# A change to a kernel

A Trainium2 kernel in Tile. Each change is traced through the code before it is run; then its result is given, and at the end why.

## The inputs

From the reference program:

~~~python
kernel_name = 'mk_seq_preln_d1_jaxref_r8_7dd5a8'
~~~

The reference program's inputs, by name, type and shape:

~~~text
L0_attn_x: float32 [8, 512, 128]
L0_attn_A: float32 [128, 128]
L0_attn_B: float32 [128, 128]
L0_attn_C: float32 [128, 128]
L0_attn_gamma: float32 [128]
L0_attn_beta: float32 [128]
L0_ffn_Wqkv: float32 [6, 128, 3072]
L0_ffn_q_scale: float32 [6, 64]
L0_ffn_k_scale: float32 [6, 64]
L0_ffn_Wo: float32 [6, 1024, 128]
L0_ffn_ln_g: float32 [6, 128]
L0_ffn_ln_b: float32 [6, 128]
L0_ffn_W1: float32 [6, 128, 682]
L0_ffn_b1: float32 [6, 682]
L0_ffn_W2: float32 [6, 341, 128]
L0_ffn_b2: float32 [6, 128]
~~~

## The kernel

This version passes the check below. Parts that the changes do not touch are left out, as marked.

~~~python
from contextlib import ExitStack
import concourse.bass as bass
import concourse.tile as tile
from concourse import mybir
from concourse._compat import with_exitstack
F32 = mybir.dt.float32
BF16 = mybir.dt.bfloat16
AF = mybir.ActivationFunctionType
ALU = mybir.AluOpType
AX = mybir.AxisListType
PSUM = bass.MemoryType.PSUM
B, S, D = 8, 512, 128
P = 128
DEPTH = 6
HEADS = 16
DH = 64
WINDOW = 32
INNER = HEADS * DH
DI = 341
KC = [(0, 128), (128, 128), (256, 85)]
EPS = 1e-5
QK_SCALE = 8.0
NEG = -1.0e30
NPAIR = HEADS // 2
GP = 4
NG = NPAIR // GP
QB = 32
KB = QB + WINDOW
NT = S // P
NBLK = S // QB
BT = P // QB
VW = DH + 1
QU = DH // 2
NU = 4
# ... lines 35 to 40 stand in the diff
    ctx: ExitStack,
    tc: tile.TileContext,
    x: bass.AP,
    abc_t: bass.AP,
    gamma: bass.AP,
    beta: bass.AP,
# ... lines 47 to 57 left out
):
    nc = tc.nc
    const = ctx.enter_context(tc.tile_pool(name="const", bufs=1))
    state = ctx.enter_context(tc.tile_pool(name="state", bufs=1))
    wpool = ctx.enter_context(tc.tile_pool(name="weights", bufs=1))
    ident = const.tile([P, P], F32, name="ident")
    nc.sync.dma_start(ident, eye)
    dram = ctx.enter_context(
# ... lines 66 to 83 stand in the diff
    nc.scalar.dma_start(rope_sb, rope)
    mask_sb = const.tile([P, 2, GP, KB], BF16, name="mask_sb")
    nc.scalar.dma_start(mask_sb, mask)
    ident_b = const.tile([P, P], BF16, name="ident_b")
    nc.vector.tensor_copy(ident_b, ident)
# ... lines 89 to 104 stand in the diff
    sel_sb = const.tile([P, QU], F32, name="sel_sb")
# ... lines 106 to 113 stand in the diff
    nc.vector.memset(ones_d, 1.0 / D)
    xT = state.tile([P, B, S], F32, name="xT")
    def load_qk(l, g):
        w = wpool.tile([P, NU, 2, P], F32, tag=f"wqk{g}", name=f"wqk{l}_{g}")
        c = g * NU * 2 * P
        nc.sync.dma_start(
            w.rearrange("p u h c -> p (u h c)"), w_qkv[l, :, c : c + NU * 2 * P]
# ... lines 121 to 131 left out
    def load_ffn_weights(l):
        w1 = wpool.tile([P, 2 * DI], F32, tag="w1", name=f"w1_{l}")
        nc.sync.dma_start(w1, w_1[l])
        w2 = wpool.tile([P, 3, D], F32, tag="w2", name=f"w2_{l}")
        nc.sync.dma_start(
            w2[:, :2, :], w_2[l, : 2 * P, :].rearrange("(c p) d -> p c d", p=P)
# ... lines 138 to 260 stand in the diff
                for t in range(NT):
# ... lines 262 to 267 stand in the diff
                    for i in "xay"
                )
                if inside:
                    self.y = nt[:, :, :, 4:8]
                nc.vector.tensor_scalar(self.x, nt[:, :, :, :4], floor, None, op)
            def solve(self):
# ... lines 274 to 277 left out
                for k in range(3):
                    nc.vector.scalar_tensor_tensor(a, x, -0.5, y, ALU.mult, ALU.mult)
                    nc.vector.tensor_mul(a, a, y)
                    nc.vector.scalar_tensor_tensor(
                        y if k < 2 else rk[:, :, :, :4], a, 1.5, y, ALU.add, ALU.mult
                    )
        def norms_by_row(nm):
            kt = mm(f"kt_{nm}")
            for t in range(NT):
                nc.tensor.transpose(
                    kt[:, t * P : (t + 1) * P],
# ... lines 289 to 304 stand in the diff
                sq = tmp.tile([P, 2, S], F32, tag="sq", name=f"sq_{nm}", bufs=4)
                t = tmp.tile([P, 2, S], F32, tag="t", name=f"t_{nm}", bufs=4)
                raw = mm(f"rawa_{nm}")
# ... lines 308 to 322 stand in the diff
                nm = f"{self.nm}_{c}"
                raw = mm(f"rawb_{nm}")
# ... lines 325 to 339 stand in the diff
                for half in range(2):
                    for c in range(NU):
                        nc.tensor.matmul(
                            nsq[c * QU : (c + 1) * QU, :],
                            sel_sb,
                            self.sqs[c][:, half, :],
                            start=(half == 0),
# ... lines 347 to 382 stand in the diff
                for j in range(2):
                    k0 = (4 * k + 2 * j + 1) * QB
                    for par in range(2):
                        nc.tensor.matmul(
                            ps[par * KB : (par + 1) * KB, j],
                            self.xs[:, k0 : k0 + KB],
                            self.wv[:, par * GP * DH : (par + 1) * GP * DH],
                            start=True,
# ... lines 391 to 396 stand in the diff
                )
            def between(self, m):
                w = 8 * m
                up = min(w + 9, NBLK)
                for r0 in range(0, P, KB):
                    lo, hi = slice(r0, r0 + QB), slice(r0 + QB, r0 + KB)
                    nc.sync.dma_start(
                        self.v[hi, w : w + 7 : 2], self.v[lo, w + 1 : w + 8 : 2]
                    )
                    nc.sync.dma_start(
                        self.v[lo, w + 2 : up : 2], self.v[hi, w + 1 : up - 1 : 2]
                    )
            def mask(self, t):
                sct = scp.tile([P, 2, S], F32, tag="sc", name=f"sc_{self.nm}_{t}")
                self.sc = sct[:, :, : GP * KB].rearrange("p a (i k) -> p a i k", k=KB)
                for blk in range(2):
                    for par in range(2):
                        rows = slice(par * DH, (par + 1) * DH)
# ... lines 415 to 421 stand in the diff
                        )
            def scores(self, t, pairs):
                for i in pairs:
                    for blk in range(BT):
# ... lines 426 to 439 stand in the diff
                nc.vector.reduce_max(mx, self.sc, AX.X)
                self.e = ep.tile([P, GP, 2, KB], F32, tag="e", name=f"e_{nm}")
                nc.vector.tensor_sub(
                    self.e.rearrange("p i a k -> p a i k"),
                    self.sc,
                    mx.unsqueeze(3).to_broadcast([P, 2, GP, KB]),
                )
            def exps(self):
                nc.scalar.activation(self.e, self.e, AF.Exp, scale=QK_SCALE)
            def turn(self, t):
                nm = f"{self.nm}_{t}"
                tp = accp.tile([P, GP, P], F32, tag="acc", name=f"tp_{nm}")
                for i in range(GP):
# ... lines 453 to 458 stand in the diff
                if pairs[0] == 0:
                    self.avs = [
                        accp.tile(
                            [P, GP, P], F32, tag="acc", name=f"av_{self.nm}_{t}_{par}"
# ... lines 463 to 465 left out
                for i in pairs:
                    for blk in range(BT):
                        for par, av in enumerate(self.avs):
                            rows = slice(par * KB, (par + 1) * KB)
                            nc.tensor.matmul(
                                av[blk * QB : (blk + 1) * QB, i, :VW],
                                self.eT[rows, i, blk * QB : (blk + 1) * QB],
                                self.v[rows, BT * t + blk, i, :],
                                start=True,
# ... lines 475 to 484 stand in the diff
                    nc.vector.reciprocal(rc, av[:, :, DH])
                    nc.vector.tensor_mul(
                        self.ao[t][:, :, par, :],
                        av[:, :, :DH],
                        rc.unsqueeze(2).to_broadcast([P, GP, DH]),
                    )
            def turn_back(self, t):
                if t == 0:
                    self.aoT = aop.tile([P, GP, S], F32, tag="ao", name=f"aoT_{self.nm}")
                at = accp.tile([P, GP, P], F32, tag="acc", name=f"at_{self.nm}_{t}")
                for i in range(GP):
# ... lines 496 to 501 stand in the diff
                for c in range(GP):
                    nc.tensor.matmul(
                        self.yp,
                        wo[:, self.g * GP + c, :],
                        self.aoT[:, c, :],
# ... lines 507 to 514 stand in the diff
                self.w1, self.w2 = ws
            def pair(self, tag, bufs, nm, j):
                return tmp.tile(
                    [P, 2, S], F32, tag=tag, name=f"{nm}_{self.nm}_{j}", bufs=bufs
                )
            def shift(self):
                self.ctr = []
                for j in range(0, GP, 2):
                    xs = self.pair("xf", 2, "xf", j)
                    b = self.b0 + j
                    nc.vector.memset(xs[D // 2 :, :, 0:1], 0.0)
                    nc.sync.dma_start(xs[: D // 2], xT[: D // 2, b : b + 2, :])
                    nc.sync.dma_start(
                        xs[D // 2 :, :, 1:], xT[D // 2 :, b : b + 2, : S - 1]
                    )
                    self.ctr += [xs[:, i, :] for i in range(2)]
# ... lines 531 to 554 left out
            def biases(self):
                bp = mm(f"bp_{self.nm}")
                for h in range(2):
                    for k, (k0, kn) in enumerate(KC):
                        nc.tensor.matmul(
                            bp[:kn, 3 * h + k : 3 * h + k + 1],
                            self.w1[:, h * DI + k0 : h * DI + k0 + kn],
                            par_sb[:, self.l, 5:6],
                            start=True,
                            stop=True,
                            skip_group_check=True,
                        )
                self.b1 = small.tile([P, 6], F32, tag="b1", name=f"b1_{self.nm}", bufs=1)
                nc.vector.tensor_copy(self.b1, par_sb[:, self.l, 7:13])
                for h in range(2):
                    for k, (k0, kn) in enumerate(KC):
                        c = slice(3 * h + k, 3 * h + k + 1)
                        nc.vector.tensor_add(self.b1[:kn, c], bp[:kn, c], self.b1[:kn, c])
# ... lines 573 to 614 left out
                gl = tmp.tile([P, S], F32, tag="bs", name=f"gl_{nm}")
# ... lines 616 to 624 left out
            def output(self, j, prs):
                b = self.b0 + j
                yp = accp.tile([P, S], F32, tag="acc", name=f"yf_{self.nm}_{j}")
                for k, (k0, kn) in enumerate(KC):
                    nc.tensor.matmul(
                        yp,
                        self.w2[:kn, k, :],
                        prs[j, k - k % 2][:kn, k % 2, :],
                        start=(k == 0),
                        stop=(k == len(KC) - 1),
                    )
                nc.vector.scalar_tensor_tensor(
                    xT[:, b, :],
                    yp,
                    par_sb[:, self.l, 6:7],
                    xT[:, b, :],
# ... lines 641 to 658 stand in the diff
            if n + 2 < len(todo):
                if t == 1 or n + 2 not in groups:
                    begin(n + 2)
                two = groups.get(n + 2)
            last, lt = (cur, t - 1) if t > 0 else (old, NT - 1)
            back, bt = (cur, t - 2) if t > 1 else (old, NT - 2 + t)
            fill = [[] for _ in range(5)]
            if one and t == 0:
                fill[0] = [one.sums]
                fill[1] = [one.norms, lambda: one.values(0), lambda: one.inv.solve()]
                fill[2] = [lambda: one.values(1), lambda: one.between(0)]
                fill[3] = [lambda: one.values(2)]
            if feed and t == 0:
                fill[4] = fill[2] + fill[3]
                fill[2] = [lambda: feed.centre((0, 1))]
# ... lines 674 to 680 stand in the diff
            if old and t == 1:
                fill[3] = [lambda: old.project(wo)]
            if two and t >= 2:
                u = 2 * t - 4
                fill[0] = [lambda: two.unit_a(u)]
                fill[1] = [lambda: two.unit_b(u)]
                fill[2] = [lambda: two.unit_a(u + 1)]
                fill[3] = [lambda: two.unit_b(u + 1)]
            if one and t == 3:
                fill[4] = [lambda: one.values(3), lambda: one.between(1)]
            if feed and t == 1:
                fill[4] = [feed.norms_back]
            if feed and t == 2:
                fill[4] = fill[2] + fill[3]
                fill[3] = fill[1]
                fill[2] = fill[0]
# ... lines 697 to 705 stand in the diff
            if cur:
                cur.mask(t)
                cur.scores(t, (0, 1))
            run(1)
            if cur:
                cur.scores(t, (2, 3))
# ... lines 712 to 714 left out
                feed.apply()
            if cur:
                cur.less_max(t)
            if feed and t == 1:
# ... lines 719 to 727 stand in the diff
                one.finish(1)
                if not feed:
                    one.finish(2)
                    one.finish(3)
# ... lines 732 to 739 left out
            if old and t == 1:
                old.add()
            if one and t == 3 and renew(n + 1):
                l, _, g = todo[n + 1]
                wv[g] = load_v(l + 1, g)
# ... lines 745 to 772 stand in the diff
            feed.shift()
            feed.centre(range(GP))
            feed.sums()
            feed.norms()
# ... lines 777 to 779 left out
        for b in range(B):
            tp = mm(f"otp_{b}")
# ... lines 782 to 785 left out
            xr = tmp.tile([P, NT, D], F32, tag="sq", name=f"xr_{b}", bufs=4)
# ... lines 787 to 790 left out
def _constants():
# ... lines 792 to 794 left out
    half = np.arange(0, DH, 2, dtype=f)
# ... lines 796 to 800 left out
    scale = base[None, :] ** power[:, None]
# ... lines 802 to 804 left out
    rope = np.stack([np.stack([np.tile(a.T, (4, 1)) for a in t], 1) for t in tabs], 1)
    rope = rope.astype(f)
# ... lines 807 to 809 left out
    first = band & ((r >= QB) | (c >= WINDOW))
# ... lines 811 to 831 left out
    qk = w[:, :, : 2 * INNER].reshape(DEPTH, D, 2, NG, 2, 4, 2, QU)
    qk = qk.transpose(0, 1, 3, 2, 4, 6, 5, 7).reshape(DEPTH, D, 2 * INNER)
# ... lines 834 to 836 left out
    b1 = col(i["L0_ffn_b1"])
    for base in (0, DI):
        for k0, kn in KC:
# ... lines 840 to 871 left out
~~~

## The check

Each version is built for the chip and then run in the instruction-level simulator with its race detector on. The run must end, and the outputs must be finite and agree with the reference within bounds. A version can fail by a data race, a semaphore race, a deadlock, NaN or inf, wrong values, a read of memory that it has not written, or a refusal by the build. The simulator fills memory that was never written with NaN and refuses most reads of bytes that still belong to an earlier tile. Tile gives a tile its slot at its first write; tiles of one tag take their slots in the order in which the code first writes them, while other ready work may be reordered; a deadlock over slots is found when the kernel is built. The race detector takes semaphore waits and drains, with what follows from them, as order. Queue order serves between TensorE's matmuls and transposes, except in the row-tile case below; on another engine it does not order a compute instruction's write after an earlier compute instruction's read, whatever the distance. It also counts as data races, when nothing orders them, two engines on one PSUM bank and 32-partition quadrant, reads included; two matmuls from different row tiles of one tiling mode into one bank and quadrant; and two Pool instructions in which different Q7 cores both read or both write the same 16 partitions, the cores being counted from each operand's start partition. A wait on an engine's compute instruction covers its earlier compute instructions. Most reads of SBUF or PSUM bytes last written under another tensor's name are refused, padding included.

## Change 1, to the kernel above

~~~diff
--- before.py
+++ after.py
@@ -35,6 +35,8 @@
 RSQRT_SEED = float(0x5F3759DF)
 I32 = mybir.dt.int32
 TB = 64
+PACE = 0.5
+KT = WINDOW + P
 PL = 13
 @with_exitstack
 def mk_seq_preln_kernel(
@@ -66,18 +68,10 @@
         tc.tile_pool(name="dram", bufs=1, space=bass.MemoryType.DRAM)
     )
     x1_d = dram.tile([P, NT, B, D], F32, name="x1_d")
-    s1x = tc.tile_pool(name="s1x", bufs=1)
-    s1p = s1x.__enter__()
-    x1 = s1p.tile([P, NT, B, D], F32, name="x1")
-    for c in range(S // P):
-        nc.sync.dma_start(
-            x1[:, c], x[:, c * P : (c + 1) * P, :].rearrange("b p d -> p b d")
-        )
-    abc = s1p.tile([P, 3, P], F32, name="abc")
-    nc.sync.dma_start(abc, abc_t)
-    gb = s1p.tile([P, 2, D], F32, name="gb")
-    nc.scalar.dma_start(gb[:, 0, :], gamma.partition_broadcast(P))
-    nc.scalar.dma_start(gb[:, 1, :], beta.partition_broadcast(P))
+    xn_d = dram.tile([P, NT, B, D], F32, name="xn_d")
+    xnT_d = dram.tile([P, NT, P, B], F32, name="xnT_d")
+    kh_d = dram.tile([4, P, GP, NT, WINDOW], F32, name="kh_d")
+    vh_d = dram.tile([4, 2, QB, NT, GP, VW], F32, name="vh_d")
     par_sb = const.tile([P, DEPTH, PL], F32, name="par_sb")
     nc.scalar.dma_start(par_sb, params)
     rope_sb = const.tile([P, 2, 3, S], F32, name="rope_sb")
@@ -89,16 +83,16 @@
     vbufs = []
     for i in range(2):
         vb = const.tile([P, NBLK, GP, VW], F32, name=f"vbuf{i}")
-        nc.gpsimd.memset(vb[:, 0], 0.0)
+        nc.gpsimd.memset(vb, 0.0)
         nc.gpsimd.memset(vb[:, :, :, DH:], 1.0)
         vbufs.append(vb)
     xbufs, kbufs = [], []
     for i in range(2):
         xb_ = const.tile([P, WINDOW + S], F32, name=f"xbuf{i}")
-        nc.gpsimd.memset(xb_[:, : WINDOW + 1], 0.0)
+        nc.gpsimd.memset(xb_, 0.0)
         xbufs.append(xb_)
-        kb_ = const.tile([P, GP, WINDOW + S], F32, name=f"kbuf{i}")
-        nc.gpsimd.memset(kb_[:, :, :WINDOW], 0.0)
+        kb_ = const.tile([P, GP, NT, KT], F32, name=f"kbuf{i}")
+        nc.gpsimd.memset(kb_[:, :, :, :WINDOW], 0.0)
         kbufs.append(kb_)
     rk = const.tile([P, NT, NU, QU], F32, name="rk")
     nc.gpsimd.memset(rk, 0.0)
@@ -106,8 +100,6 @@
     nc.scalar.dma_start(sel_sb, sel)
     selt_sb = const.tile([P, P], F32, name="selt_sb")
     nc.scalar.dma_start(selt_sb, sel_t)
-    epsb = const.tile([P, 1], F32, name="epsb")
-    nc.vector.memset(epsb, EPS)
     centre_sb = const.tile([P, P], F32, name="centre_sb")
     nc.vector.tensor_scalar_sub(centre_sb, ident, 1.0 / D)
     ones_d = const.tile([P, QU], F32, name="ones_d")
@@ -138,123 +130,216 @@
         )
         nc.sync.dma_start(w2[: DI - 2 * P, 2, :], w_2[l, 2 * P :, :])
         return w1, w2
+    s1w = wpool.tile([P, 2 * DI], F32, tag="w1", name="s1w")
+    abc = s1w[:, : 3 * P].rearrange("p (i c) -> p i c", i=3)
+    nc.sync.dma_start(abc, abc_t)
+    gb = s1w[:, 3 * P : 5 * P].rearrange("p (i c) -> p i c", i=2)
+    nc.scalar.dma_start(gb[:, 0, :], gamma.partition_broadcast(P))
+    nc.scalar.dma_start(gb[:, 1, :], beta.partition_broadcast(P))
     wqk = [load_qk(0, g) for g in range(NG)]
     wv = [load_v(0, g) for g in range(NG)]
     wo = load_wo(0)
-    ffn_w = load_ffn_weights(0)
-    with tc.tile_pool(name="s1", bufs=1) as s1, tc.tile_pool(
-        name="s1w", bufs=3
-    ) as s1w, tc.tile_pool(name="s1ps", bufs=2, space=PSUM) as s1ps:
-        def layernorm(dst, src, nm):
-            mv = s1w.tile([P, B, 2], F32, tag="mv", name=f"mv_{nm}")
-            for b in range(B):
-                st = s1w.tile([P, 6], F32, tag="st", name=f"st_{nm}_{b}", bufs=6)
-                nc.vector.bn_stats(st, src[:, b, :])
-                nc.vector.bn_aggr(mv[:, b, :], st)
-            sd = s1w.tile([P, B], F32, tag="sd", name=f"sd_{nm}")
-            nc.scalar.activation(sd, mv[:, :, 1], AF.Sqrt, bias=epsb)
-            rs = s1w.tile([P, B], F32, tag="rs", name=f"rs_{nm}")
-            nc.vector.reciprocal(rs, sd)
-            for b in range(B):
+    with tc.tile_pool(name="qk", bufs=2) as qkp, tc.tile_pool(
+        name="ao", bufs=1
+    ) as aop, tc.tile_pool(name="tmp", bufs=2) as tmp, tc.tile_pool(
+        name="e", bufs=1
+    ) as ep, tc.tile_pool(name="small", bufs=4) as small, tc.tile_pool(
+        name="rec", bufs=1
+    ) as recp, tc.tile_pool(name="acc", bufs=2, space=PSUM) as accp, tc.tile_pool(
+        name="sc", bufs=1, space=PSUM
+    ) as scp, ExitStack() as mms:
+        recs = ExitStack()
+        mmp = recs.enter_context(tc.tile_pool(name="mm3", bufs=3, space=PSUM))
+        xbp = recs.enter_context(tc.tile_pool(name="xb", bufs=1, space=PSUM))
+        def mm(nm):
+            return mmp.tile([P, S], F32, tag="mm", name=nm)
+        class Recurrence:
+            def __init__(self):
+                self.t, self.work, self.posted = 0, 0.0, 0
+                self.pieces, self.held = [], False
+                self.edge = recp.tile([P, B, NT], F32, name="edge")
+                self.hT = recp.tile([P, P, B], F32, name="hT")
+                self.xnT = {}
+            def load(self, c, src, nm, tag, bufs):
+                o = tmp.tile([P, B, D], F32, tag=tag, name=f"{nm}_{c}", bufs=bufs)
+                nc.sync.dma_start(o, src)
+                return o
+            def x_of(self, c):
+                return x[:, c * P : (c + 1) * P, :].rearrange("b p d -> p b d")
+            def stats(self, src, nm, bs=range(B)):
+                if bs[0] == 0:
+                    self.mv = small.tile([P, B, 2], F32, tag="mv", name=f"mv_{nm}", bufs=1)
+                mv = self.mv
+                for b in bs:
+                    st = small.tile([P, 6], F32, tag="st", name=f"st_{nm}_{b}", bufs=4)
+                    nc.vector.bn_stats(st, src[:, b, :])
+                    nc.vector.bn_aggr(mv[:, b, :], st)
+            def rsqrt(self, nm):
+                x_, y, a = (
+                    small.tile([P, B], F32, tag=f"r{i}", name=f"{i}_{nm}", bufs=1)
+                    for i in "xya"
+                )
+                nc.vector.tensor_scalar_add(x_, self.mv[:, :, 1], EPS)
                 nc.vector.tensor_scalar(
-                    dst[:, b, :],
-                    src[:, b, :],
-                    mv[:, b, 0:1],
-                    rs[:, b : b + 1],
-                    ALU.subtract,
-                    ALU.mult,
-                )
-        def to_feature_major(src, put, nm):
-            for q in range(B // 4):
-                tp = s1ps.tile([P, 4, P], F32, tag="tp", name=f"tp_{nm}_{q}")
+                    y.bitcast(I32), x_.bitcast(I32), -0.5, RSQRT_SEED, ALU.mult, ALU.add
+                )
+                for _ in range(3):
+                    nc.vector.scalar_tensor_tensor(a, x_, -0.5, y, ALU.mult, ALU.mult)
+                    nc.vector.tensor_mul(a, a, y)
+                    nc.vector.scalar_tensor_tensor(y, a, 1.5, y, ALU.add, ALU.mult)
+                self.rs = y
+            def normalise(self, dst, src, bs=range(B)):
+                for b in bs:
+                    nc.vector.tensor_scalar(
+                        dst[:, b, :],
+                        src[:, b, :],
+                        self.mv[:, b, 0:1],
+                        self.rs[:, b : b + 1],
+                        ALU.subtract,
+                        ALU.mult,
+                    )
+            def turned(self, src, nm, q):
+                tp = mm(f"rt_{nm}_{q}")
                 for j in range(4):
-                    nc.tensor.transpose(tp[:, j, :], src[:, 4 * q + j, :], ident)
-                put(q, tp)
-        xn = s1.tile([P, S // P, B, D], F32, name="xn")
-        xnT = s1.tile([P, S, B], F32, name="xnT")
-        hT = s1.tile([P, S, B], F32, name="hT")
-        for c in range(S // P):
-            layernorm(xn[:, c], x1[:, c], f"a{c}")
-            def put(q, tp, c=c):
-                nc.vector.tensor_copy(
-                    xnT[:, c * P : (c + 1) * P, 4 * q : 4 * q + 4].rearrange(
-                        "p t b -> p b t"
-                    ),
-                    tp,
-                )
-            to_feature_major(xn[:, c], put, f"a{c}")
-        def project(k):
-            xb = s1ps.tile([P, TB, B], F32, tag="xb", name=f"xb_{k}")
-            nc.tensor.matmul(
-                xb.rearrange("p t b -> p (t b)"),
-                abc[:, 1, :],
-                xnT[:, k * TB : (k + 1) * TB, :].rearrange("p t b -> p (t b)"),
-                start=True,
-                stop=True,
-            )
-            return xb
-        xb = project(0)
-        for k in range(S // TB):
-            nxt = project(k + 1) if k + 1 < S // TB else None
-            for tl in range(TB):
-                t = k * TB + tl
+                    nc.tensor.transpose(
+                        tp[:, j * P : (j + 1) * P], src[:, 4 * q + j, :], ident
+                    )
+                return tp.rearrange("p (b t) -> p b t", b=4)
+            def first(self, c):
+                nm = f"a{c}"
+                xc = self.load(c, self.x_of(c), "xc", "t", 4)
+                xn = tmp.tile([P, B, D], F32, tag="sq", name=f"xn_{c}", bufs=4)
+                if c:
+                    xnT = tmp.tile([P, P, B], F32, tag="u", name=f"xnT_{c}")
+                else:
+                    xnT = self.xnT[0] = recp.tile([P, P, B], F32, tag="xnT", name="xnT_0")
+                def a():
+                    self.stats(xc, nm)
+                def b():
+                    self.rsqrt(nm)
+                    self.normalise(xn, xc)
+                    nc.sync.dma_start(xn_d[:, c], xn)
+                def d():
+                    for q in range(B // 4):
+                        nc.vector.tensor_copy(
+                            xnT[:, :, 4 * q : 4 * q + 4].rearrange("p t b -> p b t"),
+                            self.turned(xn, nm, q),
+                        )
+                    if c:
+                        nc.sync.dma_start(xnT_d[:, c], xnT)
+                return [a, b, d]
+            def step(self):
+                t = self.t
+                c, tl = divmod(t, P)
+                k = tl % TB
+                if k == 0:
+                    self.xb = xbp.tile([P, TB, B], F32, tag="xb", name=f"xb_{t}")
+                    nc.tensor.matmul(
+                        self.xb.rearrange("p t b -> p (t b)"),
+                        abc[:, 1, :],
+                        self.xnT[c][:, tl : tl + TB, :].rearrange("p t b -> p (t b)"),
+                        start=True,
+                        stop=True,
+                    )
+                    if tl and c + 1 < NT:
+                        self.xnT[c + 1] = recp.tile(
+                            [P, P, B], F32, tag="xnT", name=f"xnT_{c + 1}"
+                        )
+                        nc.sync.dma_start(self.xnT[c + 1], xnT_d[:, c + 1])
                 if t > 0:
                     nc.tensor.matmul(
-                        xb[:, tl, :],
+                        self.xb[:, k, :],
                         abc[:, 0, :],
-                        hT[:, t - 1, :],
+                        self.hT[:, (t - 1) % P, :],
                         start=False,
                         stop=True,
                         skip_group_check=True,
                     )
-                nc.scalar.activation(hT[:, t, :], xb[:, tl, :], AF.Tanh)
-            xb = nxt
-        for c in range(S // P):
-            o = s1w.tile([P, B, D], F32, tag="o", name=f"o_{c}")
-            for q in range(B // 4):
-                yp = s1ps.tile([P, 4, D], F32, tag="yp", name=f"yp_{c}_{q}")
+                nc.scalar.activation(self.hT[:, tl, :], self.xb[:, k, :], AF.Tanh)
+                self.t, self.work = t + 1, 0.0
+                if tl == P - TB // 2:
+                    self.o = self.load(c, xn_d[:, c], "o", "xf", 2)
+                    self.x1 = self.load(c, self.x_of(c), "x1", "xf", 2)
+                if tl == P - 1:
+                    self.queue(c)
+                    self.held = True
+            def output(self, c, o, q):
+                yp = mm(f"yp_{c}_{q}")
                 for j in range(4):
                     nc.tensor.matmul(
-                        yp[:, j, :],
-                        hT[:, c * P : (c + 1) * P, 4 * q + j],
+                        yp[:, j * D : (j + 1) * D],
+                        self.hT[:, :, 4 * q + j],
                         abc[:, 2, :],
                         start=True,
                         stop=True,
-                    )
-                nc.vector.tensor_add(
-                    o[:, 4 * q : 4 * q + 4, :], yp, xn[:, c, 4 * q : 4 * q + 4, :]
-                )
-            layernorm(o, o, f"b{c}")
-            nc.gpsimd.tensor_mul(
-                o, o, gb[:, 0, :].unsqueeze(1).to_broadcast([P, B, D])
-            )
-            nc.gpsimd.tensor_add(
-                o, o, gb[:, 1, :].unsqueeze(1).to_broadcast([P, B, D])
-            )
-            nc.gpsimd.tensor_add(x1[:, c], x1[:, c], o)
-            nc.sync.dma_start(x1_d[:, c], x1[:, c])
-            x2 = s1w.tile([P, B, D], F32, tag="o", name=f"x2_{c}")
-            layernorm(x2, x1[:, c], f"c{c}")
-            def put2(q, tp, c=c):
-                nc.scalar.copy(xT[:, 4 * q : 4 * q + 4, c * P : (c + 1) * P], tp)
-            to_feature_major(x2, put2, f"c{c}")
-    s1x.__exit__(None, None, None)
-    with tc.tile_pool(name="qk", bufs=2) as qkp, tc.tile_pool(
-        name="ao", bufs=2
-    ) as aop, tc.tile_pool(name="tmp", bufs=2) as tmp, tc.tile_pool(
-        name="e", bufs=1
-    ) as ep, tc.tile_pool(name="small", bufs=4) as small, tc.tile_pool(
-        name="mm", bufs=4, space=PSUM
-    ) as mmp, tc.tile_pool(name="acc", bufs=2, space=PSUM) as accp, tc.tile_pool(
-        name="sc", bufs=1, space=PSUM
-    ) as scp:
-        def mm(nm):
-            return mmp.tile([P, S], F32, tag="mm", name=nm)
-        def shifted(b):
-            xs = xbufs[b % 2]
+                        skip_group_check=True,
+                    )
+                oq = o[:, 4 * q : 4 * q + 4, :]
+                nc.vector.tensor_add(oq, yp.rearrange("p (b d) -> p b d", b=4), oq)
+                if q:
+                    self.held = False
+            def queue(self, c):
+                o, x1 = self.o, self.x1
+                def scale(bs):
+                    g, b = (
+                        gb[:, i : i + 1, :].to_broadcast([P, B // 2, D]) for i in range(2)
+                    )
+                    nc.vector.tensor_mul(o[:, bs, :], o[:, bs, :], g)
+                    nc.vector.tensor_add(o[:, bs, :], o[:, bs, :], b)
+                def add():
+                    nc.vector.tensor_add(x1, x1, o)
+                    nc.sync.dma_start(x1_d[:, c], x1)
+                def turn(q):
+                    tp = self.turned(o, f"c{c}", q)
+                    sq = slice(4 * q, 4 * q + 4)
+                    nc.scalar.copy(xT[:, sq, c * P : (c + 1) * P], tp)
+                    nc.scalar.copy(self.edge[D // 2 :, sq, c], tp[D // 2 :, :, P - 1])
+                    if q:
+                        self.posted = c + 1
+                def norm(dst, src, nm):
+                    for b in range(0, B, 2):
+                        yield lambda b=b: self.stats(src, nm, (b, b + 1)), False
+                    yield lambda: self.rsqrt(nm), False
+                    for b in range(0, B, 4):
+                        yield lambda b=b: self.normalise(dst, src, range(b, b + 4)), False
+                self.pieces = [(lambda q=q: self.output(c, o, q), True) for q in range(2)]
+                self.pieces += norm(o, o, f"b{c}")
+                self.pieces += [(lambda: scale(slice(0, 4)), False)]
+                self.pieces += [(lambda: scale(slice(4, 8)), False), (add, False)]
+                self.pieces += norm(o, x1, f"c{c}")
+                self.pieces += [(lambda q=q: turn(q), True) for q in range(2)]
+            def piece(self, bank=True):
+                if self.pieces and (bank or not self.pieces[0][1]):
+                    self.pieces.pop(0)[0]()
+            def tick(self, us):
+                self.work += us
+                late = self.t % P == P - TB // 2 and self.pieces
+                if self.t < S and self.work >= PACE and not self.held and not late:
+                    self.step()
+            def need(self, c):
+                while self.posted <= c:
+                    if self.pieces:
+                        self.piece()
+                    else:
+                        self.step()
+        rec = Recurrence()
+        def shifted(b, buf):
+            xs = xbufs[buf]
             nc.sync.dma_start(xs[: D // 2, WINDOW:], xT[: D // 2, b, :])
             nc.sync.dma_start(xs[D // 2 :, WINDOW + 1 :], xT[D // 2 :, b, : S - 1])
             return xs
+        def shifted_chunk(c, h, buf):
+            xs = xbufs[buf][:, WINDOW:].rearrange("p (s k) -> p s k", k=P)
+            b, t = h * GP, c * P
+            nc.sync.dma_start(xs[: D // 2], xT[: D // 2, b : b + GP, t : t + P])
+            nc.sync.dma_start(
+                xs[D // 2 :, :, 1:], xT[D // 2 :, b : b + GP, t : t + P - 1]
+            )
+            if c:
+                nc.vector.tensor_copy(
+                    xs[D // 2 :, :, 0], rec.edge[D // 2 :, b : b + GP, c - 1]
+                )
+            return xbufs[buf]
         class Norms:
             def __init__(self, ns, op, floor, nm, inside):
                 nt = mm(f"nt_{nm}")
@@ -262,6 +347,7 @@
                     nc.tensor.transpose(
                         nt[:, t * P : (t + 1) * P], ns[:, t * P : (t + 1) * P], ident
                     )
+                rec.tick(0.6)
                 nt = nt.rearrange("p (t c j) -> p t c j", c=NU, j=QU)
                 self.x, self.a, self.y = (
                     small.tile([P, NT, NU, 4], F32, tag=f"n{i}", name=f"{i}_{nm}", bufs=2)
@@ -289,16 +375,38 @@
                     rk[:, t].rearrange("p c j -> p (c j)"),
                     ident,
                 )
+            rec.tick(0.6)
             kn = tmp.tile([P, S], F32, tag="ns", name=f"kn_{nm}")
             nc.scalar.copy(kn, kt)
             return kn
         class Group:
             def __init__(self, n, l, b, g, xs):
                 self.l, self.b, self.g, self.xs = l, b, g, xs
-                self.nm = f"{l}_{b}_{g}"
+                self.n, self.nm = n, f"{l}_{b}_{g}"
                 self.wqk, self.wv = wqk[g], wv[g]
                 self.v, self.kT = vbufs[n % 2], kbufs[n % 2]
                 self.sqs, self.ts, self.ao = {}, {}, {}
+            def rope(self, isk, i):
+                return rope_sb[:, isk, i : i + 2, :]
+            def wide(self, t):
+                return t
+            def twice(self, a):
+                return a.unsqueeze(1).to_broadcast([P, 2, S])
+            def keys(self):
+                kT = self.kT.rearrange("p i s k -> p i (s k)")
+                return kT[:, :, WINDOW : WINDOW + S]
+            def key_rows(self, t, blk):
+                kT = self.kT.rearrange("p i s k -> p i (s k)")
+                k0 = t * P + blk * QB
+                return kT[:, :, k0 : k0 + KB]
+            def first(self, t):
+                return t == 0
+            def out(self):
+                return xT[:, self.b, :]
+            def turn_halves(self, t, raw, scale, isk):
+                nc.vector.scalar_tensor_tensor(
+                    t, self.twice(raw), scale, self.rope(isk, 1), ALU.mult, ALU.mult
+                )
             def unit_a(self, c):
                 isk = c // 2
                 nm = f"{self.nm}_{c}"
@@ -308,15 +416,9 @@
                 nc.tensor.matmul(
                     raw, self.wqk[:, c, 0], self.xs[:, WINDOW:], start=True, stop=True
                 )
+                rec.tick(0.9)
                 nc.scalar.activation(sq[:, 0], raw, AF.Square)
-                nc.vector.scalar_tensor_tensor(
-                    t,
-                    raw.unsqueeze(1).to_broadcast([P, 2, S]),
-                    par_sb[:, self.l, 2 * isk : 2 * isk + 1],
-                    rope_sb[:, isk, 1:3, :],
-                    ALU.mult,
-                    ALU.mult,
-                )
+                self.turn_halves(t, raw, par_sb[:, self.l, 2 * isk : 2 * isk + 1], isk)
                 self.sqs[c], self.ts[c] = sq, t
             def unit_b(self, c):
                 isk = c // 2
@@ -325,15 +427,14 @@
                 nc.tensor.matmul(
                     raw, self.wqk[:, c, 1], self.xs[:, WINDOW:], start=True, stop=True
                 )
+                rec.tick(0.9)
                 nc.scalar.activation(self.sqs[c][:, 1], raw, AF.Square)
                 bs = tmp.tile([P, S], F32, tag="bs", name=f"bs_{nm}")
                 nc.scalar.activation(
                     bs, raw, AF.Copy, scale=par_sb[:, self.l, 2 * isk + 1 : 2 * isk + 2]
                 )
                 u = tmp.tile([P, 2, S], F32, tag="u", name=f"u_{nm}")
-                nc.gpsimd.tensor_mul(
-                    u, rope_sb[:, isk, 0:2, :], bs.unsqueeze(1).to_broadcast([P, 2, S])
-                )
+                nc.gpsimd.tensor_mul(self.wide(u), self.rope(isk, 0), self.twice(bs))
                 nc.gpsimd.tensor_add(self.ts[c], self.ts[c], u)
             def sums(self):
                 nsq = mm(f"nsq_{self.nm}")
@@ -347,36 +448,40 @@
                             stop=(half == 1),
                             skip_group_check=True,
                         )
+                    rec.tick(0.93)
                 self.ns = tmp.tile([P, S], F32, tag="ns", name=f"ns_{self.nm}")
                 nc.scalar.copy(self.ns, nsq)
             def norms(self):
                 self.inv = Norms(self.ns, ALU.max, 1e-24, self.nm, True)
             def norms_back(self):
                 self.kn = norms_by_row(self.nm)
-            def spread(self):
+            def spread(self, cs):
                 nm = self.nm
-                self.qT = qkp.tile([P, GP, S], F32, tag="qT", name=f"qT_{nm}")
-                self.bcs = []
-                for c in range(NU):
-                    bc = mm(f"bc_{nm}_{c}")
+                if cs[0] == 0:
+                    self.qT = qkp.tile([P, GP, S], F32, tag="qT", name=f"qT_{nm}")
+                    self.bcs = {}
+                for c in cs:
+                    self.bcs[c] = mm(f"bc_{nm}_{c}")
                     rows = slice(c * QU, (c + 1) * QU)
                     nc.tensor.matmul(
-                        bc, selt_sb[rows], self.kn[rows], start=True, stop=True
-                    )
-                    self.bcs.append(bc)
+                        self.bcs[c], selt_sb[rows], self.kn[rows], start=True, stop=True
+                    )
+                    rec.tick(0.25)
             def finish(self, c):
                 isk, hg = divmod(c, 2)
                 t = self.ts[c]
                 nc.vector.tensor_mul(
                     t, t, self.bcs[c].unsqueeze(1).to_broadcast([P, 2, S])
                 )
-                dst = self.kT[:, :, WINDOW:] if isk else self.qT
+                dst = self.keys() if isk else self.qT
                 for pi in range(2):
                     for half in range(2):
-                        nc.sync.dma_start(
-                            dst[half::2, 2 * hg + pi, :],
-                            t[pi * DH : (pi + 1) * DH, half, :],
-                        )
+                        src = t[pi * DH : (pi + 1) * DH, half, :]
+                        if isk:
+                            src = self.as_keys(src)
+                        nc.sync.dma_start(dst[half::2, 2 * hg + pi], src)
+            def as_keys(self, a):
+                return a
             def values(self, k):
                 pst = mm(f"vps_{self.nm}_{k}")
                 ps = pst.rearrange("p (j c) -> p j c", j=2)
@@ -391,6 +496,7 @@
                             stop=True,
                             skip_group_check=True,
                         )
+                    rec.tick(0.5)
                 nc.scalar.copy(
                     self.v[:, 4 * k + 1 : 4 * k + 4 : 2, :, :DH],
                     ps.rearrange("p j (i d) -> p j i d", d=DH),
@@ -415,7 +521,7 @@
                         nc.tensor.matmul(
                             self.sc[blk * DH : (blk + 1) * DH, par],
                             ident_b[rows, rows],
-                            mask_sb[rows, min(2 * t + blk, 1)],
+                            mask_sb[rows, 0 if blk == 0 and self.first(t) else 1],
                             start=True,
                             stop=False,
                             skip_group_check=True,
@@ -426,14 +532,16 @@
                         for par in range(2):
                             rows = slice(par * DH, (par + 1) * DH)
                             q0 = t * P + blk * QB
+                            kT = self.key_rows(t, blk)
                             nc.tensor.matmul(
                                 self.sc[blk * QB : (blk + 1) * QB, par, i, :],
                                 self.qT[rows, i, q0 : q0 + QB],
-                                self.kT[rows, i, q0 : q0 + KB],
+                                kT[rows, i, :],
                                 start=False,
                                 stop=True,
                                 skip_group_check=True,
                             )
+                rec.tick(0.4)
             def less_max(self, t):
                 nm = f"{self.nm}_{t}"
                 mx = small.tile([P, 2, GP], F32, tag="mx", name=f"mx_{nm}")
@@ -453,6 +561,7 @@
                     nc.tensor.transpose(
                         tp[:, i, :], self.e[:, i].rearrange("p a k -> p (a k)"), ident
                     )
+                rec.tick(0.5)
                 self.eT = ep.tile([P, GP, P], F32, tag="eT", name=f"eT_{nm}")
                 nc.scalar.copy(self.eT, tp)
             def average(self, t, pairs):
@@ -475,10 +584,11 @@
                                 stop=True,
                                 skip_group_check=True,
                             )
+                rec.tick(0.4)
             def divide(self, t):
                 nm = f"{self.nm}_{t}"
                 self.ao[t] = ep.tile(
-                    [P, GP, 2, DH], F32, tag="ao", name=f"ao_{nm}", bufs=2
+                    [P, GP, 2, DH], F32, tag="ao", name=f"ao_{nm}", bufs=1
                 )
                 for par, av in enumerate(self.avs):
                     rc = small.tile([P, GP], F32, tag="rc", name=f"rc_{nm}_{par}")
@@ -496,6 +606,7 @@
                     nc.tensor.transpose(
                         at[:, i, :], self.ao[t][:, i].rearrange("p a d -> p (a d)"), ident
                     )
+                rec.tick(0.5)
                 nc.scalar.copy(self.aoT[:, :, t * P : (t + 1) * P], at)
             def project(self, wo):
                 self.yp = mm(f"yo_{self.nm}")
@@ -507,8 +618,69 @@
                         start=(c == 0),
                         stop=(c == GP - 1),
                     )
+                    rec.tick(0.86)
             def add(self):
-                nc.vector.tensor_add(xT[:, self.b, :], self.yp, xT[:, self.b, :])
+                out = self.out()
+                nc.vector.tensor_add(out, self.as_keys(self.yp), out)
+        class ChunkGroup(Group):
+            def __init__(self, n, c, h, g, xs):
+                super().__init__(n, 0, f"c{c}h{h}", g, xs)
+                self.c, self.h = c, h
+                self.place = 2 * h + g
+            def rope(self, isk, i):
+                r = rope_sb[:, isk, i : i + 2, self.c * P : (self.c + 1) * P]
+                return r.unsqueeze(2).to_broadcast([P, 2, NT, P])
+            def wide(self, t):
+                return t.rearrange("p h (s k) -> p h s k", k=P)
+            def twice(self, a):
+                return self.as_keys(a).unsqueeze(1).to_broadcast([P, 2, NT, P])
+            def as_keys(self, a):
+                return a.rearrange("p (s k) -> p s k", k=P)
+            def turn_halves(self, t, raw, scale, isk):
+                for half in range(2):
+                    nc.vector.scalar_tensor_tensor(
+                        self.as_keys(t[:, half]),
+                        self.as_keys(raw),
+                        scale,
+                        self.rope(isk, 1)[:, half],
+                        ALU.mult,
+                        ALU.mult,
+                    )
+            def keys(self):
+                return self.kT[:, :, :, WINDOW:]
+            def key_rows(self, t, blk):
+                return self.kT[:, :, t, blk * QB : blk * QB + KB]
+            def first(self, t):
+                return self.c == 0
+            def out(self):
+                b = self.h * GP
+                return xT[:, b : b + GP, self.c * P : (self.c + 1) * P]
+            def finish(self, c):
+                super().finish(c)
+                if c == 3 and self.c:
+                    nc.sync.dma_start(self.kT[:, :, :, :WINDOW], kh_d[self.place])
+            def between(self, m):
+                w = 8 * m
+                for j, r0 in enumerate(range(0, P, KB)):
+                    lo, hi = slice(r0, r0 + QB), slice(r0 + QB, r0 + KB)
+                    nc.sync.dma_start(
+                        self.v[hi, w : w + 7 : 2], self.v[lo, w + 1 : w + 8 : 2]
+                    )
+                    nc.sync.dma_start(
+                        self.v[lo, w + 2 : w + 7 : 4], self.v[hi, w + 1 : w + 6 : 4]
+                    )
+                    if self.c:
+                        nc.sync.dma_start(
+                            self.v[lo, w : w + 5 : 4],
+                            vh_d[self.place, j, :, 2 * m : 2 * m + 2],
+                        )
+            def keep(self):
+                if self.c + 1 < NT:
+                    nc.sync.dma_start(kh_d[self.place], self.kT[:, :, :, P:])
+                    for j, r0 in enumerate(range(0, P, KB)):
+                        nc.sync.dma_start(
+                            vh_d[self.place, j], self.v[r0 + QB : r0 + KB, 3::4]
+                        )
         class Feed:
             def __init__(self, l, b0, ws):
                 self.l, self.b0, self.nm = l, b0, f"{l}_{b0}"
@@ -641,18 +813,31 @@
                     ALU.add,
                     ALU.add,
                 )
-        todo = [(l, b, g) for l in range(DEPTH) for b in range(B) for g in range(NG)]
+        parts = [(0, 0), (0, 1), (1, 0), (1, 1), (2, 0), (3, 0), (2, 1), (3, 1)]
+        todo = [(0, part, g) for part in parts for g in range(NG)]
+        todo += [(l, b, g) for l in range(1, DEPTH) for b in range(B) for g in range(NG)]
+        GL = B * NG
+        NREC = 9
         groups = {}
         xs = None
         def begin(n):
             nonlocal xs
             l, b, g = todo[n]
+            buf = (n // 2) % 2
+            if l == 0:
+                c, h = b
+                if g == 0:
+                    rec.need(c)
+                    xs = shifted_chunk(c, h, buf)
+                groups[n] = ChunkGroup(n, c, h, g, xs)
+                return
+            if n < GL + 4 and g == 0:
+                nc.vector.memset(xbufs[buf][D // 2 :, WINDOW : WINDOW + 1], 0.0)
             if g == 0:
-                xs = shifted(b)
+                xs = shifted(b, buf)
             groups[n] = Group(n, l, b, g, xs)
         def renew(n):
-            l, b, g = todo[n]
-            return b == B - 1 and l + 1 < DEPTH
+            return n % GL >= GL - 2 and n + 2 < len(todo)
         def slot(n, t, feed=None):
             cur, one, two = groups.get(n), groups.get(n + 1), None
             old = groups.get(n - 1)
@@ -674,7 +859,10 @@
                 fill[3] = [lambda: feed.centre((2, 3))]
             if one and t == 1:
                 fill[0] = [one.norms_back]
-                fill[1] = [one.spread, lambda: one.finish(0)]
+                fill[1] = [lambda: one.spread(range(4)), lambda: one.finish(0)]
+                if n < NREC:
+                    fill[1] = [lambda: one.spread((0, 1, 2)), lambda: one.finish(0)]
+                    fill[2] = [lambda: one.spread((3,))]
             if feed and t == 1:
                 fill[0] += [feed.sums]
                 fill[1] = [feed.norms] + fill[1]
@@ -697,9 +885,14 @@
                 fill[0], fill[1] = [], [lambda: one.values(3), lambda: one.between(1)]
             if feed and t == 3:
                 fill[4] = []
+            until = rec.t + 11
             def run(k):
                 for f in fill[k]:
                     f()
+                if t != 1 or k == 0:
+                    rec.piece()
+                elif k < 4:
+                    rec.piece(False)
             run(0)
             if last:
                 last.turn(lt)
@@ -719,9 +912,11 @@
                 feed.inv.solve()
             if back:
                 back.turn_back(bt)
-            if cur:
+            if cur and n >= NREC:
                 cur.exps()
             run(2)
+            if cur and n < NREC:
+                cur.exps()
             if last:
                 last.average(lt, (0, 1))
             if one and t == 1:
@@ -745,28 +940,51 @@
             if two and t == 3 and renew(n + 2):
                 l, _, g = todo[n + 2]
                 wqk[g] = load_qk(l + 1, g)
+            if one and t == 3 and one.l == 0:
+                one.keep()
+            while rec.t < min(until, S) and not rec.held:
+                rec.step()
         with tc.manual_schedule():
+            ahead = rec.first(0)
+            for f in ahead:
+                f()
+            ahead = [f for c in range(1, NT) for f in rec.first(c)]
+            while rec.t < P:
+                if rec.t % 8 == 7 and ahead:
+                    ahead.pop(0)()
+                rec.step()
+            for _ in range(2):
+                rec.piece()
+            while rec.posted == 0:
+                rec.piece()
+                rec.step()
             for t in (2, 3):
                 slot(-2, t)
             feed = soon = None
             for n in range(-1, len(todo) + 1):
-                l, b, g = todo[n + 1] if n + 1 < len(todo) else (0, 0, 0)
+                m, l = n % GL, n // GL
+                if n == NREC:
+                    rec.need(NT - 1)
+                    recs.close()
+                    mmp = mms.enter_context(tc.tile_pool(name="mm", bufs=4, space=PSUM))
+                    ffn_w = load_ffn_weights(0)
                 for t in range(NT):
-                    if t == 3 and g == 1 and b == GP:
-                        soon = Feed(l, 0, ffn_w)
-                        soon.biases()
-                        biases = soon.b1
-                        soon.shift()
-                    if t == 3 and g == 1 and b == 0 and l > 0:
-                        soon = Feed(l - 1, GP, ffn_w)
-                        soon.b1 = biases
-                        soon.shift()
+                    if t == 3 and n < len(todo) - 1:
+                        if n == 12 or (m == 8 and l > 0):
+                            soon = Feed(l, 0, ffn_w)
+                            soon.biases()
+                            biases = soon.b1
+                            soon.shift()
+                        if m == 0 and l > 0:
+                            soon = Feed(l - 1, GP, ffn_w)
+                            soon.b1 = biases
+                            soon.shift()
                     slot(n, t, feed)
                     if feed and t == 2 and feed.b0 == GP:
                         ffn_w = load_ffn_weights(feed.l + 1)
                 feed, soon = soon, None
                 old = groups.pop(n - 1, None)
-                if old and old.b == B - 1 and old.g == 1 and old.l + 1 < DEPTH:
+                if old and old.n % GL == GL - 1 and old.n + 1 < len(todo):
                     wo = load_wo(old.l + 1)
             feed = Feed(DEPTH - 1, GP, ffn_w)
             feed.b1 = biases
~~~

### Trace

1. Hunks in order.
 - Constants: `PACE`, `KT = 160`.
 - The `s1x` tiles go; DRAM tiles `xn_d`, `xnT_d`, `kh_d`, `vh_d` arrive.
 - `vbuf` and `xbuf` are zeroed whole; `kbuf` becomes `[P, GP, NT, KT]`; `epsb` goes.
 - `abc`/`gb` move into a `w1`-tag tile, and the first `load_ffn_weights(0)` moves to n = 9.
 - Pools: `ao` bufs 1, new `rec`, `mm3` with 3 banks plus `xb` with 1, later `mm` with 4.
 - `Recurrence` replaces stage 1, cut into steps and pieces, with `tick` calls throughout.
 - `Group` gains hooks, and `ChunkGroup` handles layer 0 by chunk with DRAM history.
 - `spread` takes a list; ep `ao` has bufs 1; `todo`, `begin`, `renew`, `slot` and the main loop are rewritten.

2. PSUM: acc 2, sc `[P, 2, S]` fp32 = 4 KiB = 2 banks, mm3 3, xb `64*8*4` = 2 KiB = 1. That is 8. After `recs.close()`, mm 4 gives 8 again. `mm` reads `mmp` by closure, so it follows the reassignment.

3. SBUF bytes per partition, printed tiles:
 - const 75840 (vbuf 33280, kbuf 20480, rope 12288, xbuf 4352, rest 5440); xT 16384; weights about 20672.
 - qT 16384; aoT 8192; tmp (sq, t 16384 each; u, xf 8192 each; bs, ns 4096 each) 57344; ep 6144; small about 2112; rec 8320.
 - The sum is 211392. The Trainium skill puts about 208 KiB (212992) as usable, so 1600 remain.
 - The earlier version's same sum is about 209984: minus rec 8320, kbuf 3072 and small 288, plus 8192, 2048 and epsb 32. Unseen Feed tags could matter; those printed in `tmp` reuse `xf` and `bs`. No overflow is shown, but the margin is thin.

4. Recurrence start. `first(0)` emits xc_0, xn_0, xnT_0. Then xc_1..3 load into tag `t` (4 slots, four tiles). Tag `u` has 2 slots for xnT_1..3, and each is released by its store to `xnT_d`. `ahead` holds 9 closures, popped at t = 7, 15, ..., 71. At t = 64 the step loads `xnT_d[:, 1]`, whose write was popped at t = 23. At t = 192 chunk 2's was popped at 47, and at 320 chunk 3's at 71. Does xnT_1 wait on later reads of xnT_0, with one slot? The projection at tl = 64 is emitted just above the load and is the last reader. No cycle.

5. Step. Projection `start=True` sets the xb columns' bits; the step's `start=False` matmul adds. Step 0 has no recurrent matmul. At t = 128, `hT[:, 127]` is read and `hT[:, 0]` overwritten. Is output(0) emitted first? At tl = 127 `held = True`; the startup pops exactly two pieces, both `output`, and the second clears it. `tick` and the end loop test `held`; `need` empties pieces before stepping. Closed.

6. Pieces: 2 + 7 + 3 + 7 + 2 = 21. `o`/`x1` use `xf`, 2 slots, next loaded 96 steps later. The end loop lacks the `late` test. Can pieces still be pending then? A slot pops up to 5 pieces, 4 at t = 1, so about 5 or 6 slots are needed. A slot makes at least 11 steps unless `held` or `S` stops the end loop, and by its ticks at most about 15, so roughly 55 to 90 steps pass. That stays under 96. `need` drains pieces first.

7. mm with three slots. At t = 1, n < 9: run(0) does norms_back, then a piece with a bank. run(1): `spread((0, 1, 2))` takes three and `finish(0)` frees one; the piece after it is `piece(False)`. run(2): `spread((3,))` takes the freed slot. Then `one.finish(1)`, 2 and 3. `old.project` sits in fill[3]; the call of run(3) is not printed, but the printed order puts the finishes after run(2) and the average. At t = 0, nt is held across `values(0)`, two of three. Steps inside ticks take no mm tile. No cycle is shown.

8. `ao` slots. `back.turn_back(t-2)` comes before exps and run(2). The divide for t-1 needs the averages that follow, so one ep `ao` slot suffices. aoT of n is last read by project in slot n+1, t = 1; aoT of n+1 starts at t = 2. Closed for printed users.

9. Chunk shift. (0, 0) uses xbuf0 and (0, 1) xbuf1, where column 0 of the upper half is zero from the full memset. For c > 0 `edge[..., c-1]` fills it, written by `turn` of chunk c-1, which `need(c)` forces. It keeps the value before the residual add, as the shift requires. At n = 16 and 18 the memset restores zero in column WINDOW. A pair's buffer is last read by values(3) a slot before its refill.

10. Values. `values(k)` stores lo = block 4k and hi = 4k+1 at index 4k+1. Chunk between(0): hi of 0, 2, 4, 6 from lo of 1, 3, 5, 7; lo of 2, 6 from hi of 1, 5; lo of 0, 4 from `vh_d[..., 0:2]`. between(1) does the same eight on. `keep` saves hi of 3::4, the last block of each sample. For c = 0, lo of 0, 4, 8, 12 holds zeros and is masked by index 0 when `blk == 0`. While `last.average(3)` reads blocks 12..15 of the same vbuf at t = 0, the new group writes blocks up to 11, later in program order.

11. Keys. Key row end: `96 + 64 = 160 = KT`. `kh_d` takes columns 128..159, tokens 96..127, and loads columns 0..31. Place 0 is written for c = 0 in slot -1 and read for n = 4 in slot 3; (2, 0) at n = 8 is kept in slot 7 and read for n = 10 in slot 9. In layer 1 the flat view reads at most column 543, all rewritten but the first 32, which hold finite masked values.

12. Operands. `tensor_mul` on GpSimd has three free dims with a stride-0 one, all SBUF; `less_max` already gives a `tensor_sub` three unmergeable free dims. The scalar_tensor_tensor is split to two free dims. `tensor_add(out, as_keys(yp), out)` has one PSUM input. The edge copy starts at partition 64 on both sides. All legal as printed.

13. Layer handover. Batches 0..3 finish chunk 3 with n = 11, added in slot 12 at t = 1; Feed(0, 0) shifts in slot 12 at t = 3 and runs in slot 13; begin(16) comes in slot 14. Batches 4..7 end with n = 15, added in slot 16, and Feed(0, GP) begins at its t = 3. `w1_0` overwrites abc/gb only after `need(NT - 1)`, so all pieces are emitted. `ffn_w` exists before n = 12. `renew` gives the old condition: n % 16 >= 14, not the last layer.

14. Arithmetic. The rsqrt is seed plus three Newton steps on var + EPS; `o` is xn from DRAM plus y, normalised, scaled, added to a fresh x, stored in x1_d, normalised again and turned into xT. This matches the removed stage.

15. Weighing: the riskiest new access is the overwrite of the single-chunk `hT` while output still reads it, closed by `if q: self.held = False` with the two startup pieces. Residual risk is SBUF margin and unseen Feed uses. The forecast is a pass.

Verdict before the run: it passes the check (chance of passing: 80 in 100).

### Result

The version passed the check.

## Why change 1 passed

A near version was refused by the build:

~~~text
ValueError: Not enough space for pool "rec" with 8.125 kb per partition, max_allocated=0 in MemoryType.SB. There was 7.53125 kb per partition left
  Pool allocated at kernel.py:146
  line 1084, in kernel: mk_seq_preln_kernel(tc, **args)
~~~

From that version to this one:

~~~diff
--- before.py
+++ after.py
@@ -36,5 +36,5 @@
 I32 = mybir.dt.int32
 TB = 64
-PACE = 0.35
+PACE = 0.5
 KT = WINDOW + P
 PL = 13
@@ -589,5 +589,5 @@
                 nm = f"{self.nm}_{t}"
                 self.ao[t] = ep.tile(
-                    [P, GP, 2, DH], F32, tag="ao", name=f"ao_{nm}", bufs=2
+                    [P, GP, 2, DH], F32, tag="ao", name=f"ao_{nm}", bufs=1
                 )
                 for par, av in enumerate(self.avs):
@@ -670,6 +670,9 @@
                         self.v[lo, w + 2 : w + 7 : 4], self.v[hi, w + 1 : w + 6 : 4]
                     )
-                    if m == 0 and self.c:
-                        nc.sync.dma_start(self.v[lo, 0::4], vh_d[self.place, j])
+                    if self.c:
+                        nc.sync.dma_start(
+                            self.v[lo, w : w + 5 : 4],
+                            vh_d[self.place, j, :, 2 * m : 2 * m + 2],
+                        )
             def keep(self):
                 if self.c + 1 < NT:
~~~

The narrowest place is SBUF. The message refuses pool "rec" at 8.125 KiB with 7.53125 KiB left. The three `rec` tiles give that size: 128 bytes for `edge`, 4096 for `hT`, 4096 for `xnT`, 8320 in all. One `ao` tile is `4*2*64*4` = 2048 bytes, so `bufs=1` raises the space before `rec` to 9.53125 KiB and leaves 1.40625 KiB. The rule, that pools open together must fit in a partition, comes from the message.

One slot is enough in the printed order: `back.turn_back(bt)`, the last reader, stands before the averages whose result the next `divide` turns into `ao`.

The near version also differs in `between`. It copied `self.v[lo, 0::4]`, blocks 0, 4, 8 and 12, at m = 0. Without a feed, that call is in `fill[2]`, so it comes before `last.average(lt, (0, 1))`, while group n-1 still needs block 12 of the same buffer at its t = 3. The old average would then likely read another group's values; the build stopped first, so this was not run. The passing line `self.v[lo, w : w + 5 : 4]` touches only 0 and 4 then, and, without a feed, 8 and 12 at t = 3.

On a chip. No chip run of this version is shown, and a pass in the simulator leaves that open.

The trace in hindsight. Step 3 decided it, with step 8 for the single `ao` slot. Step 3, "so 1600 remain", is false: 7.53125 + 2 - 8.125 = 1.40625 KiB, or 1440 bytes; the 160-byte difference is not explained by printed lines. Step 10, "later in program order", is false: without a feed, values(0) runs in `run(1)`, and values(1) and between(0) in `run(2)`, both before `last.average`, while values(2) is in `fill[3]`, whose call is not printed; the closing fact is that blocks 0 to 11 are disjoint from 12 to 15. Steps 6 (about 15 steps a slot), 7 (the call of run(3)) and 8 (the call of divide) rested on estimates or left-out lines. The pass settles the doubts on space, on slots and on the unseen Feed tags.

To carry over. When a change adds a pool to a nearly full SBUF, sum every pool in bytes and check that a tag cut to one slot is last read before its next write. When writes to a buffer shared by alternate groups are moved, list the exact blocks against the earlier group's reads that come later in program order.
